# A change to a kernel

A Trainium2 kernel in raw Bass. Each change is traced through the code before it is run; then its result is given, and at the end why.

## The inputs

From the reference program:

~~~python
kernel_name = 'mk_early_fusion_embed_d1_tok_img1024_r4_794f15'
~~~

The reference program's inputs, by name, type and shape:

~~~text
x: float32 [16, 3, 96, 96]
x_txt: int32 [16, 32]
L0_tok_W: float32 [256, 768]
L0_tok_b: float32 [256]
L0_txt_weight_l: float32 [32000, 128]
L0_txt_weight_r: float32 [128, 256]
L0_attn_W_q: float32 [256, 1024]
L0_attn_W_k: float32 [256, 1024]
L0_attn_W_v: float32 [256, 1024]
L0_attn_W_gate: float32 [256, 1024]
L0_attn_b_gate: float32 [1024]
L0_attn_W_o: float32 [1024, 256]
L0_ffn_Wg: float32 [256, 8]
L0_ffn_W1: float32 [8, 256, 512]
L0_ffn_b1: float32 [8, 512]
L0_ffn_W2: float32 [8, 512, 256]
L0_ffn_b2: float32 [8, 256]
~~~

## The kernel

This version passes the check below. Parts that the changes do not touch are left out, as marked.

~~~python
from contextlib import ExitStack
import numpy as np
import concourse.bass as bass
from concourse import mybir
F32 = mybir.dt.float32
F32R = mybir.dt.float32r
I32 = mybir.dt.int32
U32 = mybir.dt.uint32
ALU = mybir.AluOpType
ACT = mybir.ActivationFunctionType
AX_X = mybir.AxisListType.X
P = 128
B, NP, NT = 16, 36, 32
T = NP + NT
TOK = B * T
D, PD = 256, 768
KE = 128
VOCAB = 32000
H, DK = 16, 64
HP = H // 2
E, FH = 8, 512
DC, PC, FC = D // P, PD // P, FH // P
HALF = TOK // 2
GB = 4
G = B // GB
GT = GB * T
HB = B // 2
U_LIMIT = 1e25
LN_EPS = 1e-5
MATS = 3
GATE, KEY, QUERY = range(MATS)
WA = MATS * DC * P
WG = WA + 1 + DC * P
VW = 2 * P
WV = DC * VW
VT = -(-TOK // P)
VC = -(-VT // 2)
VTAIL = TOK - (VT - 1) * P
IT = HP // 2
def score_parts(g):
    end, at, parts = GT * (g + 1), 0, []
    for r, t0 in ((2 * g, GT * g), (2 * g + 1, P * (2 * g + 1)), (2 * g + 2, P * (2 * g + 2))):
        t1 = end - 2 * T if r == 2 * g else end
        parts.append((r, t0, t1, at))
        at += t1 - t0
    return parts, at
PARTS = [score_parts(g)[0] for g in range(G)]
PW = [score_parts(g)[1] for g in range(G)]
PAT = [sum(PW[:g]) for g in range(G)]
WF = DC * FH
EP = 3
RT = -(-TOK // P)
DUP = RT * P - TOK
PICKS = 2
A = PICKS * RT
NB = (PICKS * TOK - E) // P + E
BN = -(-TOK // P)
OPB = (0, 1, 2, 3, 5)
XG = 3
NY = 4
COMB = ((0, 3), (3, 6), (6, 8), (8, 9))
UNROLL = 2 * XG
assert (NB - 6) % UNROLL == 0
def build(nc, x_idx, patches, w_tok, b_tok, w_l, w_r, w_attn, w_v, w_o, w_gate, w_1, w_2, b_1, b_2, out, xrows, yrows):
    with ExitStack() as ctx:
        def sem(name):
            return ctx.enter_context(nc.semaphore(name))
        cursor = [16512]
        def sb(name, shape, dt=F32, at=None):
            c = cursor if at is None else at
            t = nc.alloc_sbuf_tensor_at(name, shape, dt, offset=c[0])
            c[0] += -(-int(np.prod(shape[1:])) * 4 // 32) * 32
            assert c[0] <= nc.sbuf_usable_end
            return t
        hT = sb("hT", [P, DC, TOK])
        at_xn = cursor[0]
        xnhi = sb("xnhi", [P, DC, TOK], F32R)
        xnlo = sb("xnlo", [P, DC, TOK], F32R)
        start_o = cursor[0]
        oT = sb("oT", [P, HP, TOK])
        wo = sb("wo", [P, HP, D])
        end_o = cursor[0]
        causal = sb("causal", [P, sum(PW)])
        first = sb("first", [P, HALF])
        ident = sb("ident", [P, P])
        mean_w = sb("mean_w", [P, P])
        ones = sb("ones", [P, 1])
        eps = sb("eps", [P, 1])
        warm = sb("warm", [P, 1])
        btok = sb("btok", [P, DC])
        u_ok = sb("u_ok", [P, B])
        ok_col = sb("ok_col", [P, 1])
        ok_sum = sb("ok_sum", [1, 1], I32)
        b1 = sb("b1", [P, E, FC])
        wg = sb("wg", [P, DC, E])
        tri = sb("tri", [P, P], F32R)
        ones_m = sb("ones_m", [P, P], F32R)
        expert_no = sb("expert_no", [P, RT, PICKS, E])
        steps = sb("steps", [P, E, BN])
        block_start = sb("block_start", [P, NB])
        block_no = sb("block_no", [P, NB, E])
        place = sb("place", [P, P])
        row_no = sb("row_no", [P, RT, PICKS])
        ones_e = sb("ones_e", [P, E])
        spare_no = sb("spare_no", [P, NB])
        top = sb("top", [P, RT, E])
        topi = sb("topi", [P, RT, E], U32)
        low = sb("low", [P, RT, E])
        pr = sb("pr", [P, RT, E])
        rs = sb("rs", [P, 2, RT])
        share = sb("share", [P, RT, PICKS])
        blocks = sb("blocks", [P, 1 + E])
        before = sb("before", [P, E])
        idx_i = sb("idx_i", [P, G], I32)
        idx_f = sb("idx_f", [P, G])
        idx_n = sb("idx_n", [P, G])
        idx_u = sb("idx_u", [P, G], U32)
        start_w = cursor[0]
        pt = sb("pt", [P, 2, PC, HB * NP])
        wtok = sb("wtok", [P, PC, D])
        gath = sb("gath", [P, G, KE])
        gT = sb("gT", [P, B * NT])
        wr = sb("wr", [P, D])
        cursor[0] = max(cursor[0], start_w + E * WF * 4)
        start = cursor[0]
        u_g = sb("u_g", [P, TOK])
        U = sb("U", [P, TOK])
        invU = sb("invU", [P, TOK])
        qraw = sb("qraw", [P, TOK])
        kU = [sb(f"kU{i}", [P, VT * P]) for i in range(2)]
        ln_end = cursor[0]
        at_xc = cursor[0]
        qA = [sb(f"qA{i}", [P, TOK]) for i in range(2)]
        vt = [sb(f"vt{i}", [P, VT, VW]) for i in range(2)]
        pb = [sb(f"pb{i}", [P, 2, max(PW)]) for i in range(2)]
        pb_end = cursor[0]
        start_hi = (nc.sbuf_usable_end - E * WF * 4) // 32 * 32
        assert pb_end <= start_hi
        w1hi = nc.alloc_sbuf_tensor_at("w1hi", [P, E, WF], F32R, offset=start_hi)
        cursor[0] = start_hi
        wraw = [sb(f"wraw{i}", [P, WA + 1]) for i in range(2)]
        bneg = [sb(f"bneg{i}", [P, 1]) for i in range(2)]
        whi = [sb(f"whi{i}", [P, MATS, DC, P], F32R) for i in range(2)]
        wlo = [sb(f"wlo{i}", [P, MATS, DC, P], F32R) for i in range(2)]
        wv = sb("wv", [P, DC, VW])
        wvhi = sb("wvhi", [P, DC, VW], F32R)
        wvlo = sb("wvlo", [P, DC, VW], F32R)
        assert cursor[0] <= start_hi + E * WF * 4
        over = [start_w]
        w1 = sb("w1", [P, E, WF], at=over)
        w1lo = nc.alloc_sbuf_tensor_at("w1lo", [P, E, WF], F32R, offset=start_w)
        yin = nc.alloc_sbuf_tensor_at("yin", [P, PICKS, RT, D], F32, offset=start_w)
        assert PICKS * RT * D <= E * WF
        w2 = sb("w2", [P, E, WF], at=over)
        b2 = sb("b2", [P, E, D], at=over)
        hrow = sb("hrow", [P, RT, D], at=over)
        at_place = sb("at_place", [P, A, P], F32R, at=over)
        assert over[0] <= start_hi
        over = [at_xn]
        xrow = sb("xrow", [P, RT, D], at=over)
        xT = [sb(f"xT{i}", [P, D], at=over) for i in range(2)]
        pick = sb("pick", [P, RT, PICKS, E], F32R, at=over)
        spread = [sb(f"spread{i}", [P, 6], at=over) for i in range(2)]
        moments = sb("moments", [P, RT, 2], at=over)
        std = sb("std", [P, RT], at=over)
        rstd_r = sb("rstd_r", [P, RT], at=over)
        shift = sb("shift", [P, RT], at=over)
        rank_e = sb("rank_e", [P, 2 * PICKS, E], at=over)
        rank_f = sb("rank_f", [P, A], at=over)
        rank_i = sb("rank_i", [P, A], I32, at=over)
        place_i = sb("place_i", [P, A], I32, at=over)
        place_of = sb("place_of", [P, A], at=over)
        assert over[0] <= start_o
        over = [start_o]
        more = sb("more", [P, E, BN], at=over)
        base_e = sb("base_e", [P, A, E], at=over)
        base = sb("base", [P, A], at=over)
        high = sb("high", [P, A], at=over)
        border = sb("border", [P, A], at=over)
        in_block = sb("in_block", [P, A, NB], F32R, at=over)
        table = sb("table", [P, NB], at=over)
        token = sb("token", [P, NB], at=over)
        spare = sb("spare", [P, NB], at=over)
        gather_u = sb("gather_u", [P, NB], U32, at=over)
        scatter_u = sb("scatter_u", [P, NB], U32, at=over)
        passed = sb("passed", [P, NB, E], at=over)
        owner = sb("owner", [P, NB], at=over)
        owner_i = sb("owner_i", [P, NB], I32, at=over)
        xg = [sb(f"xg{i}", [P, D], at=over) for i in range(XG)]
        xthi = [sb(f"xthi{i}", [P, D], F32R, at=over) for i in range(2)]
        xtlo = [sb(f"xtlo{i}", [P, D], F32R, at=over) for i in range(2)]
        hb = [sb(f"hb{i}", [P, FH], at=over) for i in range(2)]
        hr = [sb(f"hr{i}", [P, FH], at=over) for i in range(2)]
        yb = [sb(f"yb{i}", [P, D], at=over) for i in range(NY)]
        assert over[0] <= end_o, (over[0], end_o)
        xc = nc.alloc_sbuf_tensor_at("xc", [P, 2, DC, HALF], F32, offset=at_xc)
        over = [start]
        gx = sb("gx", [P, DC, TOK], at=over)
        gq, ga, gsum, gprod = (sb(n, [P, TOK], at=over) for n in ("gq", "ga", "gsum", "gprod"))
        gk = [sb(f"gk{i}", [P, TOK], at=over) for i in range(2)]
        gv = [sb(f"gv{i}", [P, TOK], at=over) for i in range(2)]
        head_sum = sb("head_sum", [P, P], at=over)
        gw = sb("gw", [P, WG], at=over)
        assert over[0] <= pb_end
        assert cursor[0] <= nc.sbuf_usable_end, cursor[0]
        ps = ctx.enter_context(nc.psum_tensor("ps", [P, 8, 512], F32))
        def slot(k, n=GT):
            return ps[:, 2 * k:2 * k + 2, 0:n]
        def half(t, c, lead=()):
            return t[(slice(None),) + lead + (slice(c * HALF, (c + 1) * HALF),)].rearrange(
                "p (j n) -> p j n", j=2)
        def banks(t):
            return t.rearrange("p (j n) -> p j n", j=2)
        def squares(c):
            return oT[:, DC * c:DC * (c + 1), 0:HALF]
        def rstd(c):
            return oT[:, 2 * DC + c, 0:HALF]
        def deviation_at(c):
            return oT[:, 2 * DC + 2 + c, 0:HALF]
        def token0(r):
            return min(r * P, TOK - P)
        def last_group(r):
            return (token0(r) + P - 1) // GT
        s_idx_in, s_idx, s_gath = sem("s_idx_in"), sem("s_idx"), sem("s_gath")
        s_emb_in = [sem(f"s_emb_in{i}") for i in range(EP + 1)]
        s_wr, s_wo, s_wg = sem("s_wr"), sem("s_wo"), sem("s_wg")
        s_const = sem("s_const")
        s_gt_mm, s_gt = sem("s_gt_mm"), sem("s_gt")
        s_patch_mm, s_text_mm, s_emb, s_txt = sem("s_patch_mm"), sem("s_text_mm"), sem("s_emb"), sem("s_txt")
        s_mean, s_xc, s_sq, s_var, s_std = sem("s_mean"), sem("s_xc"), sem("s_sq"), sem("s_var"), sem("s_std")
        s_rstd, s_xn, s_xnhi, s_xnlo = sem("s_rstd"), sem("s_xn"), sem("s_xnhi"), sem("s_xnlo")
        s_wload = [sem("s_wload0"), sem("s_wload1")]
        s_whi, s_wlo = sem("s_whi"), sem("s_wlo")
        s_proj, s_exp, s_u, s_scan, s_ku = sem("s_proj"), sem("s_exp"), sem("s_u"), sem("s_scan"), sem("s_ku")
        s_uok, s_qraw, s_a, s_qa = sem("s_uok"), sem("s_qraw"), sem("s_a"), sem("s_qa")
        s_vmm, s_vev, s_pmm, s_p, s_omm, s_o = (sem(n) for n in ("s_vmm", "s_vev", "s_pmm", "s_p", "s_omm", "s_o"))
        s_wv, s_wvhi, s_wvlo = sem("s_wv"), sem("s_wvhi"), sem("s_wvlo")
        s_okcol, s_okmm, s_ok, s_way = sem("s_okcol"), sem("s_okmm"), sem("s_ok"), sem("s_way")
        s_op, s_mom, s_std2, s_shift, s_norm, s_hrow = (
            sem(n) for n in ("s_op", "s_mom", "s_std2", "s_shift", "s_norm", "s_hrow"))
        s_turn, s_xT, s_lgmm, s_pick, s_count, s_ranked = (
            sem(n) for n in ("s_turn", "s_xT", "s_lgmm", "s_pick", "s_count", "s_ranked"))
        s_xrows, s_out = sem("s_xrows"), sem("s_out")
        s_yin, s_comb = [sem(f"s_yin{i}") for i in range(len(COMB))], sem("s_comb")
        s_scat = [sem(f"s_scat{i}") for i in range(NY)]
        s_prob, s_exps, s_share, s_place, s_entry, s_tabmm, s_owner, s_tab = (
            sem(n) for n in ("s_prob", "s_exps", "s_share", "s_place", "s_entry", "s_tabmm", "s_owner", "s_tab"))
        s_w1, s_w2, s_bias, s_w1hi, s_w1lo, s_xthi = (
            sem(n) for n in ("s_w1", "s_w2", "s_bias", "s_w1hi", "s_w1lo", "s_xthi"))
        s_gx = [sem(f"s_gx{i}") for i in range(XG)]
        s_tx, s_xt, s_up, s_hb, s_th, s_hr, s_dn, s_yb = (
            sem(n) for n in ("s_tx", "s_xt", "s_up", "s_hb", "s_th", "s_hr", "s_dn", "s_yb"))
        s_gw, s_gset, s_gproj, s_gread, s_gterm, s_gbc, s_gdone = (
            sem(n) for n in ("s_gw", "s_gset", "s_gproj", "s_gread", "s_gterm", "s_gbc", "s_gdone"))
        s_link, s_link2, s_first, s_causal = sem("s_link"), sem("s_link2"), sem("s_first"), sem("s_causal")
        block = ctx.enter_context(nc.Block())
        def early(n, count):
            return isinstance(n, int) and n < count
        def proj_done(hp, mat, c):
            return MATS * c + mat + 1 if early(hp, 1) else 2 * MATS * hp + 2 * mat + c + 1
        def proj_slot(hp, mat, c):
            return {GATE: 0, KEY: 1, QUERY: 3}[mat] if early(hp, 1) else c
        EVEN, ODD = {2: 0, 4: 1, 5: 2}, {3: 3, 5: 4}
        FIRST = {1: 0, 2: 1, 3: 2, 4: 3, 5: 4}
        def value_chunks(hp):
            if hp == 1:
                return FIRST
            return {} if hp // 2 + 1 >= IT else ODD if hp % 2 else EVEN
        @block.sync
        def _(sp):
            sp.dma_start(idx_i[:], x_idx).then_inc(s_idx_in, 16)
            for i in range(EP):
                k = slice(i * PC // EP, (i + 1) * PC // EP)
                sp.dma_start(wtok[:, k], w_tok[:, k]).then_inc(s_emb_in[i], 16)
                sp.dma_start(pt[:, 0, k], patches[0, :, k]).then_inc(s_emb_in[i], 16)
                if i == 0:
                    sp.dma_start(wr[:], w_r).then_inc(s_wr, 16)
                    sp.dma_start(btok[:], b_tok).then_inc(s_wr, 16)
            sp.dma_start(pt[:, 1], patches[1]).then_inc(s_emb_in[EP], 16)
            for hp in range(2):
                sp.dma_start(wraw[hp][:], w_attn[hp, :, 0:WA + 1]).then_inc(s_wload[hp], 16)
                if hp == 0:
                    sp.dma_start(wv[:], w_v[0]).then_inc(s_wv, 16)
            sp.dma_start(wo[:], w_o).then_inc(s_wo, 16)
            sp.dma_start(wg[:], w_gate).then_inc(s_wg, 16)
            sp.dma_start(b1[:], b_1).then_inc(s_bias, 16)
            def load_value_weights(k):
                sp.wait_ge(s_wvlo, k)
                sp.dma_start(wv[:], w_v[k]).then_inc(s_wv, 16)
            load_value_weights(1)
            for hp in range(1, HP):
                if hp + 1 < HP:
                    sp.wait_ge(s_wlo, hp)
                    sp.dma_start(wraw[(hp + 1) % 2][:], w_attn[hp + 1, :, 0:WA + 1]).then_inc(s_wload[(hp + 1) % 2], 16)
                k = hp // 2 + 1
                if hp % 2 and k + 1 < IT:
                    load_value_weights(k + 1)
                for e in (hp - 1,) if hp < HP - 1 else (hp - 1, hp):
                    sp.dma_start(w1[:, e], w_1[:, e]).then_inc(s_w1, 16)
            sp.wait_ge(s_ok, 1)
            in_range = sp.value_load(ok_sum[0:1, 0:1], min_val=0, max_val=P)
            with sp.If(in_range < P):
                with sp.Fori(0, HP) as hp:
                    sp.wait_ge(s_gdone, hp + 1)
                    sp.dma_start(gw[:], w_attn[bass.ds(hp, 1)].rearrange("o p n -> (o p) n")
                                 ).then_inc(s_gw, 16)
            sp.wait_ge(s_way, 1)
            sp.wait_ge(s_o, 4 * HP)
            sp.dma_start(w2[:], w_2).then_inc(s_w2, 16)
            sp.dma_start(b2[:], b_2.to_broadcast([P, E * D])).then_inc(s_bias, 16)
            for r in range(RT):
                sp.wait_ge(s_norm, r + 1)
                p0 = DUP if r == RT - 1 else 0
                for i in range(PICKS):
                    at = i * TOK + token0(r)
                    sp.dma_start(xrows[at + p0:at + P], xrow[p0:P, r]).then_inc(s_xrows, 16)
            sp.wait_ge(s_xrows, 16 * PICKS * RT)
            for i in range(NY):
                sp.wait_ge(s_scat[i], 16 * len(range(i, NB, NY)))
            for n, (r0, r1) in enumerate(COMB):
                for i in range(PICKS):
                    at = i * TOK + min(r0 * P, TOK - P)
                    sp.dma_start(yin[:, i, r0:r1],
                                 yrows[at:at + (r1 - r0) * P].rearrange("(q p) d -> p q d", p=P)
                                 ).then_inc(s_yin[n], 16)
            for n, (r0, r1) in enumerate(COMB):
                sp.wait_ge(s_comb, n + 1)
                if r1 < RT:
                    sp.dma_start(out[r0 * P:r1 * P].rearrange("(q p) d -> p q d", p=P), yin[:, 1, r0:r1]
                                 ).then_inc(s_out, 16)
                else:
                    sp.dma_start(out[r0 * P:TOK], yin[DUP:P, 1, r0]).then_inc(s_out, 16)
            sp.wait_ge(s_out, 16 * len(COMB))
        def three(pe, outs, pairs):
            for n, dst in enumerate(outs):
                for i, (shi, slo, mhi, mlo) in enumerate(pairs):
                    pe.matmul(dst, slo, mhi[n], start=(i == 0), stop=False)
                    pe.matmul(dst, shi, mlo[n], start=False, stop=False)
                    last = pe.matmul(dst, shi, mhi[n], start=False, stop=(i == len(pairs) - 1))
            return last
        @block.tensor
        def _(pe):
            def embed_patches(c):
                for k in range(PC):
                    if c == 0 and k % (PC // EP) == 0:
                        pe.wait_ge(s_emb_in[k // (PC // EP)], 32)
                    if c == 1 and k == 0:
                        pe.wait_ge(s_emb_in[EP], 16)
                    for m in range(DC):
                        last = pe.matmul(ps[:, 4 * c + m, 0:HB * NP], wtok[:, k, m * P:(m + 1) * P],
                                         pt[:, c, k, :], start=(k == 0), stop=(k == PC - 1))
                last.then_inc(s_patch_mm, 1)
            def embed_text(c):
                if c == 0:
                    pe.wait_ge(s_const, 5)
                    pe.wait_ge(s_gath, 16 * G)
                    for g in range(G):
                        last = pe.transpose(ps[:, 7, g * P:(g + 1) * P], gath[:, g, :], ident[:])
                    last.then_inc(s_gt_mm, 1)
                    pe.wait_ge(s_gt, 1)
                    pe.wait_ge(s_wr, 32)
                for m in range(DC):
                    last = pe.matmul(ps[:, 4 * c + 2 + m, 0:HB * NT], wr[:, m * P:(m + 1) * P],
                                     gT[:, c * HB * NT:(c + 1) * HB * NT], start=True, stop=True)
                last.then_inc(s_text_mm, 1)
            def mean(c):
                pe.wait_ge(s_emb, c + 1)
                pe.wait_ge(s_txt, c + 1)
                for j in range(2):
                    for m in range(DC):
                        last = pe.matmul(ps[:, 4 * c + j, 0:GT], mean_w[:], half(hT, c, (m,))[:, j, :],
                                         start=(m == 0), stop=(m == DC - 1))
                last.then_inc(s_mean, 1)
            def variance(c):
                pe.wait_ge(s_sq, c + 1)
                for j in range(2):
                    for m in range(DC):
                        last = pe.matmul(ps[:, 4 * c + j, 0:GT], mean_w[:], banks(squares(c)[:, m, :])[:, j, :],
                                         start=(m == 0), stop=(m == DC - 1))
                last.then_inc(s_var, 1)
            def keep_warm(n, bank):
                for _ in range(n):
                    pe.matmul(ps[:, bank, :], mean_w[:], first[:, 0:512], start=True, stop=True)
            def project(hp, par, mat, c):
                k = proj_slot(hp, mat, c)
                pairs = [(whi[par][:, mat, m, :], wlo[par][:, mat, m, :],
                          [half(xnhi, c, (m,))[:, j, :] for j in range(2)],
                          [half(xnlo, c, (m,))[:, j, :] for j in range(2)]) for m in range(DC)]
                three(pe, [ps[:, 2 * k + j, 0:GT] for j in range(2)], pairs).then_inc(s_proj, 1)
            def first_projections():
# ... lines 391 to 404 left out
            def first_values(j):
                if j >= 2:
                    pe.wait_ge(s_vev, j - 1)
                value_tiles(j, 4 + j % 2)
            def value_tiles(j, bank):
                for q in range(2 if j < VC - 1 else 1):
                    r = 2 * j + q
                    w = P if r < VT - 1 else VTAIL
                    tok = slice(r * P, r * P + w)
                    dst = ps[0:w, bank, q * VW:(q + 1) * VW]
                    for m in range(DC):
                        pe.matmul(dst, xnlo[:, m, tok], wvhi[:, m, :], start=(m == 0), stop=False)
                        pe.matmul(dst, xnhi[:, m, tok], wvlo[:, m, :], start=False, stop=False)
                        last = pe.matmul(dst, xnhi[:, m, tok], wvhi[:, m, :], start=False, stop=(m == DC - 1))
                last.then_inc(s_vmm, 1)
            def values(k, j):
                pe.wait_ge(s_wvlo, k + 1)
                pe.wait_ge(s_vev, VC * k + j)
                value_tiles(j, 6)
            def pair_scores(a, par, g, bank=4):
                pe.wait_ge(s_qa, 2 * a + 1 + g // 2)
                pe.wait_ge(s_ku, 2 * a + 2)
                if not (early(a, 1) and g == 0):
                    pe.wait_ge(s_p, 4 * a + g)
                for r, t0, t1, at in PARTS[g]:
                    for h in range(2):
                        k = slice(DK * h, DK * (h + 1))
                        last = pe.matmul(ps[:, bank + h, at:at + t1 - t0], kU[par][k, r * P:(r + 1) * P],
                                         qA[par][k, t0:t1], start=True, stop=True)
                last.then_inc(s_pmm, 1)
# ... lines 435 to 453 left out
                def chunk(at):
                    if at in chunks:
                        values(hp // 2 + 1, chunks[at])
# ... lines 457 to 505 left out
            def out_part(r, a0, a1):
                tok, bank = slice(token0(r), token0(r) + P), OPB[r % len(OPB)]
                if a0 == 0:
                    if r >= len(OPB):
                        pe.wait_ge(s_hrow, r - len(OPB) + 1)
                    for m in range(DC):
                        pe.matmul(ps[:, bank, m * P:(m + 1) * P], hT[:, m, tok], ident[:], start=(m == 0), stop=False)
                for a in range(a0, a1):
                    last = pe.matmul(ps[:, bank, 0:D], oT[:, a, tok], wo[:, a, :], start=False, stop=(a == HP - 1))
                if a1 == HP:
                    last.then_inc(s_op, 1)
# ... lines 517 to 533 left out
            def general():
                with pe.Fori(0, HP) as hp:
                    pe.wait_ge(s_gw, 16 * hp + 16)
                    pe.wait_ge(s_gdone, hp + 1)
                    for mat in range(MATS + 1):
                        pe.wait_ge(s_gread, 4 * hp + mat + 1)
                        col = mat * DC * P + mat // MATS
                        for c in range(2):
                            for j in range(2):
                                for m in range(DC):
                                    w = gw[:, col + m * P:col + (m + 1) * P]
                                    last = pe.matmul(ps[:, 2 * c + j, 0:GT], w, half(gx, c, (m,))[:, j, :],
                                                     start=(m == 0), stop=(m == DC - 1))
                        last.then_inc(s_gproj, 1)
                    with pe.Fori(0, T) as d:
                        pe.wait_ge(s_gterm, T * hp + d + 1)
                        for c in range(2):
                            for j in range(2):
                                last = pe.matmul(ps[:, 2 * c + j, 0:GT], head_sum[:], half(gprod, c)[:, j, :],
                                                 start=True, stop=True)
                        last.then_inc(s_gbc, 1)
# ... lines 555 to 564 left out
            def turn(r):
                pe.wait_ge(s_norm, r + 1)
                if r >= 1:
                    pe.wait_ge(s_xT, r)
                for m in range(DC):
                    o = m * P
                    last = pe.transpose(ps[:, 4, o:o + P], xrow[:, r, m * P:(m + 1) * P], ident[:])
                last.then_inc(s_turn, 1)
            def logits(r):
                pe.wait_ge(s_xT, r + 1)
                if r >= 1:
                    pe.wait_ge(s_pick, r)
                for m in range(DC):
                    last = pe.matmul(ps[:, 6, r * E:(r + 1) * E], xT[r % 2][:, m * P:(m + 1) * P], wg[:, m, :],
                                     start=(m == 0), stop=(m == DC - 1))
                last.then_inc(s_lgmm, 1)
# ... lines 581 to 585 left out
                def add(matrix, moved, c0, c1, start, stop=False):
                    return pe.matmul(ps[:, 7, lo + c0 * E:lo + c1 * E], matrix[:], moved, start=start, stop=stop)
                def all_of(q, i, c0, c1, start=False, stop=False):
                    add(ones_m, pick[:, q, i:i + 1].to_broadcast([P, c1 - c0, E]), c0, c1, start, stop)
# ... lines 590 to 651 left out
            def turn_x(b, par, buf=None, count=None):
                if isinstance(b, int):
                    buf, count = b % XG, 16 * (b // XG + 1)
                pe.wait_ge(s_gx[buf], count)
                if not early(b, 2):
                    pe.wait_ge(s_xt, b - 1)
                for m in range(DC):
                    last = pe.transpose(ps[:, 7 * par, m * P:(m + 1) * P], xg[buf][:, m * P:(m + 1) * P], ident[:])
                last.then_inc(s_tx, 1)
            def expert_of(b):
                at = owner_i[0:1, b:b + 1] if isinstance(b, int) else owner_i[0:1, bass.ds(b, 1)]
                return pe.value_load(at, min_val=0, max_val=E - 1)
# ... lines 664 to 676 left out
            def turn_h(b, par):
                pe.wait_ge(s_hb, b + 1)
                if not early(b, 2):
                    pe.wait_ge(s_hr, b - 1)
                for j in range(FC):
                    last = pe.transpose(ps[:, 3 + par, j * P:(j + 1) * P], hb[par][:, j * P:(j + 1) * P], ident[:])
                last.then_inc(s_th, 1)
            def down(b, par):
                e = expert_of(b)
                pe.wait_ge(s_hr, b + 1)
                if not early(b, 2):
                    pe.wait_ge(s_yb, b - 1)
                for j in range(FC):
                    last = pe.matmul(ps[:, 5 + par, 0:D], hr[par][:, j * P:(j + 1) * P],
                                     w2[:, bass.ds(e, 1), j * D:(j + 1) * D].rearrange("p o n -> p (o n)"),
                                     start=(j == 0), stop=(j == FC - 1))
                last.then_inc(s_dn, 1)
            def block_step(b, par, buf=None, count=None):
                up(b + 1, 1 - par)
                turn_x(b + 2, par, buf, count)
                turn_h(b, par)
                down(b - 1, 1 - par)
            keep_warm(3, 0)
            for a in range(A):
                if a % RT == 0:
                    pe.wait_ge(s_entry, a // RT + 1)
                pe.wait_ge(s_place, a + 1)
                last = pe.matmul(ps[:, 6, 0:NB], at_place[:, a, :], in_block[:, a], start=(a == 0), stop=(a == A - 1))
            last.then_inc(s_tabmm, 1)
            keep_warm(4, 0)
            pe.wait_ge(s_owner, 1)
            pe.wait_ge(s_w1lo, E)
            pe.wait_ge(s_w2, 16)
            pe.wait_ge(s_hrow, RT)
            turn_x(0, 0)
            turn_x(1, 1)
            up(0, 0)
            up(1, 1)
            turn_x(2, 0)
            turn_h(0, 0)
            block_step(1, 1)
            block_step(2, 0)
            with pe.Fori(0, (NB - 6) // UNROLL) as i:
                for k in range(UNROLL):
                    block_step(UNROLL * i + 3 + k, (3 + k) % 2, (5 + k) % XG, 32 * i + 16 * ((5 + k) // XG + 1))
            block_step(NB - 3, 1)
            up(NB - 1, 1)
            turn_h(NB - 2, 0)
            down(NB - 3, 1)
            turn_h(NB - 1, 1)
            down(NB - 2, 0)
            down(NB - 1, 1)
        @block.scalar
        def _(act):
            def embed_patches(c):
                act.wait_ge(s_patch_mm, c + 1)
                for m in range(DC):
                    last = act.activation(
                        hT[:, m, c * HALF:(c + 1) * HALF].rearrange("p (b t) -> p b t", t=T)[:, :, 0:NP],
                        ps[:, 4 * c + m, 0:HB * NP].rearrange("p (b t) -> p b t", t=NP),
                        ACT.Identity, bias=btok[:, m:m + 1])
                last.then_inc(s_emb, 1)
            def square(c):
                act.wait_ge(s_xc, c + 1)
                act.activation(squares(c), xc[:, c], ACT.Square).then_inc(s_sq, 1)
            def deviation(c):
                act.wait_ge(s_var, c + 1)
                act.activation(banks(deviation_at(c)), slot(2 * c), ACT.Sqrt, bias=eps[:]).then_inc(s_std, 1)
            def split_stream(c):
                act.wait_ge(s_xn, c + 1)
                act.activation(xnhi[:, :, c * HALF:(c + 1) * HALF], xc[:, c], ACT.Copy).then_inc(s_xnhi, 1)
            def load_table(func):
                act.activation(warm[:], eps[:], func)
            def split_pair(hp, par, wload):
                act.wait_ge(s_wload[par], wload)
                if not early(hp, 2):
                    act.wait_ge(s_proj, 2 * MATS * (hp - 1))
                act.activation(whi[par][:].rearrange("p a b n -> p (a b n)"), wraw[par][:, 0:WA], ACT.Copy)
                act.activation(bneg[par][:], wraw[par][:, WA:WA + 1], ACT.Copy, scale=-1.0).then_inc(s_whi, 1)
            def split_values(k):
                act.wait_ge(s_wv, 16 * k + 16)
                if not early(k, 1):
                    act.wait_ge(s_vmm, VC * k)
                act.activation(wvhi[:], wv[:], ACT.Copy).then_inc(s_wvhi, 1)
            def evacuate_gate(hp, par, c):
                tok = slice(c * HALF, (c + 1) * HALF)
                act.wait_ge(s_whi, hp + 1)
                act.wait_ge(s_proj, proj_done(hp, GATE, c))
                if not early(hp, 1):
                    act.wait_ge(s_scan, 2 * hp - 1 + c)
                later = u_g[:, tok].rearrange("p (b t) -> p b t", t=T)[:, :, 1:T]
                act.activation(u_g[:, tok].rearrange("p (j b t) -> p j b t", j=2, t=T)[:, :, :, 1:T],
                               slot(proj_slot(hp, GATE, c)).rearrange("p j (b t) -> p j b t", t=T)[:, :, :, 1:T],
                               ACT.Exp, bias=bneg[par][:], scale=-1.0).then_inc(s_exp, 1)
                act.wait_ge(s_exp, 2 * hp + 1 + c)
                act.activation(later, later, ACT.Copy, bias=1.0).then_inc(s_u, 1)
            def evacuate_q(hp, c):
                act.wait_ge(s_proj, proj_done(hp, QUERY, c))
                if not early(hp, 1):
                    act.wait_ge(s_qa, 2 * hp - 1 + c)
                act.activation(half(qraw, c), slot(proj_slot(hp, QUERY, c)), ACT.Copy).then_inc(s_qraw, 1)
            def evacuate_values(k, j, bank=6):
                act.wait_ge(s_vmm, VC * k + j + 1)
                if j < VC - 1:
                    act.activation(vt[k % 2][:, 2 * j:2 * j + 2].rearrange("p q d -> p (q d)"), ps[:, bank, :], ACT.Copy
                                   ).then_inc(s_vev, 1)
                else:
                    act.activation(vt[k % 2][0:VTAIL, 2 * j], ps[0:VTAIL, bank, 0:VW], ACT.Copy).then_inc(s_vev, 1)
            def evacuate_o(a, g, bank=7):
                act.wait_ge(s_omm, 4 * a + g + 1)
                act.activation(oT[:, a, g * GT:(g + 1) * GT], ps[:, bank, 0:GT], ACT.Copy
                               ).then_inc(s_o, 1)
            def pair_step(hp):
                par, chunks = hp % 2, value_chunks(hp)
                def chunk(at):
                    if at in chunks:
                        evacuate_values(hp // 2 + 1, chunks[at])
                evacuate_gate(hp, par, 0)
                if not early(hp, 2):
                    evacuate_o(hp - 2, G - 1)
                evacuate_gate(hp, par, 1)
                if hp + 1 < HP:
                    split_pair(hp + 1, 1 - par, 16 * ((hp + 1) // 2 + 1))
                chunk(1)
                evacuate_o(hp - 1, 0)
                chunk(2)
                evacuate_q(hp, 0)
                chunk(3)
                evacuate_o(hp - 1, 1)
                chunk(4)
                evacuate_q(hp, 1)
                evacuate_o(hp - 1, 2)
                chunk(5)
            def split_expert(e):
                act.activation(w1hi[:, e], w1[:, e], ACT.Copy).then_inc(s_w1hi, 1)
            act.wait_ge(s_const, 4)
            load_table(ACT.Sqrt)
            act.wait_ge(s_wr, 32)
            embed_patches(0)
            embed_patches(1)
            split_pair(0, 0, 16)
            split_values(0)
            square(0)
            square(1)
            deviation(0)
            deviation(1)
            load_table(ACT.Exp)
            split_pair(1, 1, 16)
            split_stream(0)
            evacuate_gate(0, 0, 0)
            split_stream(1)
            evacuate_q(0, 0)
            evacuate_values(0, 0, 4)
            evacuate_values(0, 1, 5)
            evacuate_gate(0, 0, 1)
            evacuate_values(0, 2, 4)
            evacuate_values(0, 3, 5)
            evacuate_q(0, 1)
            evacuate_values(0, 4, 4)
            for hp in range(1, HP):
                if hp == 1 or (hp % 2 == 0 and hp // 2 + 1 < IT):
                    split_values(hp // 2 + 1)
                pair_step(hp)
            act.wait_ge(s_w1, 16 * E)
            split_expert(0)
            evacuate_o(HP - 2, G - 1)
            split_expert(1)
            split_expert(2)
            for g in range(G):
                evacuate_o(HP - 1, g, bank=6 + g % 2)
                if g < G - 1:
                    split_expert(3 + 2 * g)
                    if g < 2:
                        split_expert(4 + 2 * g)
            def general():
                with act.Fori(0, HP) as hp:
                    act.wait_ge(s_gw, 16 * hp + 16)
                    act.wait_ge(s_gdone, hp + 1)
                    act.activation(bneg[0][:], gw[:, WA:WA + 1], ACT.Copy, scale=-1.0).then_inc(s_gset, 1)
                    act.wait_ge(s_gset, hp + 1)
                    act.wait_ge(s_gproj, 4 * hp + 1)
                    for c in range(2):
                        last = act.activation(half(ga, c), slot(c), ACT.Exp, bias=bneg[0][:], scale=-1.0)
                    last.then_inc(s_gread, 1)
            act.wait_ge(s_ok, 1)
            in_range = act.value_load(ok_sum[0:1, 0:1], min_val=0, max_val=P)
            with act.If(in_range < P):
                general()
            def relu(b, par):
                at = owner_i[0:1, b:b + 1] if isinstance(b, int) else owner_i[0:1, bass.ds(b, 1)]
                e = act.value_load(at, min_val=0, max_val=E - 1)
                act.wait_ge(s_th, b + 1)
                if not early(b, 2):
                    act.wait_ge(s_dn, b - 1)
                for j in range(FC):
                    col = b1[:, bass.ds(e, 1), j:j + 1].rearrange("p o n -> p (o n)")
                    last = act.activation(hr[par][:, j * P:(j + 1) * P], ps[:, 3 + par, j * P:(j + 1) * P], ACT.Relu,
                                          bias=col)
                last.then_inc(s_hr, 1)
            load_table(ACT.Sqrt)
            def deviation_of(r):
                act.wait_ge(s_mom, r + 1)
                act.activation(std[:, r:r + 1], moments[:, r, 1:2], ACT.Sqrt, bias=eps[:]).then_inc(s_std2, 1)
            def normalise_of(r):
                act.wait_ge(s_shift, r + 1)
                act.activation(xrow[:, r], ps[:, OPB[r % len(OPB)], 0:D], ACT.Identity, bias=shift[:, r:r + 1],
                               scale=rstd_r[:, r:r + 1]).then_inc(s_norm, 1)
            def keep_row(r):
                act.activation(hrow[:, r], ps[:, OPB[r % len(OPB)], 0:D], ACT.Copy).then_inc(s_hrow, 1)
            def keep_turned(r):
                act.wait_ge(s_turn, r + 1)
                if r >= 2:
                    act.wait_ge(s_lgmm, r - 1)
                act.activation(xT[r % 2][:], ps[:, 4, 0:D], ACT.Copy).then_inc(s_xT, 1)
            deviation_of(0)
            for r in range(4):
                if r < 3:
                    deviation_of(r + 1)
                normalise_of(r)
                keep_row(r)
            keep_turned(0)
            keep_turned(1)
            deviation_of(4)
            normalise_of(4)
            keep_row(4)
            keep_turned(2)
            keep_turned(3)
            deviation_of(5)
            normalise_of(5)
            keep_row(5)
            keep_turned(4)
            deviation_of(6)
            normalise_of(6)
            keep_row(6)
            keep_turned(5)
            keep_turned(6)
            deviation_of(7)
            normalise_of(7)
            keep_row(7)
            keep_turned(7)
            deviation_of(8)
            normalise_of(8)
            keep_turned(8)
            keep_row(8)
            load_table(ACT.Exp)
            act.wait_ge(s_prob, 1)
            act.activation(pr[:], low[:], ACT.Exp).then_inc(s_exps, 1)
            act.wait_ge(s_owner, 1)
            act.wait_ge(s_bias, 32)
            relu(0, 0)
            relu(1, 1)
            relu(2, 0)
            with act.Fori(3, NB - 1, 2) as i:
                relu(i, 1)
                relu(i + 1, 0)
            relu(NB - 1, 1)
        @block.vector
        def _(dve):
            links = [0]
            def link(ins):
                links[0] += 1
                ins.then_inc(s_link, 1)
                dve.wait_ge(s_link, links[0])
            dve.wait_ge(s_idx_in, 16)
            link(dve.tensor_copy(idx_f[:], idx_i[:]))
            link(dve.tensor_scalar(idx_n[:], idx_f[:], 0.0, float(VOCAB), ALU.is_lt, ALU.mult))
            link(dve.tensor_tensor(idx_f[:], idx_f[:], idx_n[:], ALU.add))
            dve.tensor_scalar(idx_u[:], idx_f[:], 0.0, float(VOCAB - 1), ALU.max, ALU.min).then_inc(s_idx, 1)
            dve.memset(u_ok[:], 1.0).then_inc(s_uok, 1)
            dve.wait_ge(s_gt_mm, 1)
            dve.tensor_copy(gT[:], ps[:, 7, :]).then_inc(s_gt, 1)
            def embed_text(c):
                dve.wait_ge(s_text_mm, c + 1)
                for m in range(DC):
                    last = dve.tensor_copy(
                        hT[:, m, c * HALF:(c + 1) * HALF].rearrange("p (b t) -> p b t", t=T)[:, :, NP:T],
                        ps[:, 4 * c + 2 + m, 0:HB * NT].rearrange("p (b t) -> p b t", t=NT))
                last.then_inc(s_txt, 1)
            def centre(c):
                dve.wait_ge(s_mean, c + 1)
                dve.wait_ge(s_emb, c + 1)
                dve.wait_ge(s_txt, c + 1)
                for m in range(DC):
                    last = dve.tensor_tensor(banks(xc[:, c, m, :]), half(hT, c, (m,)), slot(2 * c), ALU.subtract)
                last.then_inc(s_xc, 1)
            def normalise(c):
                dve.wait_ge(s_std, c + 1)
                dve.reciprocal(rstd(c), deviation_at(c)).then_inc(s_rstd, 1)
                dve.wait_ge(s_rstd, c + 1)
                dve.wait_ge(s_sq, c + 1)
                for m in range(DC):
                    last = dve.tensor_tensor(xc[:, c, m, :], xc[:, c, m, :], rstd(c), ALU.mult)
                last.then_inc(s_xn, 1)
            def split_stream(c):
                dve.wait_ge(s_xnhi, c + 1)
                tok = slice(c * HALF, (c + 1) * HALF)
                dve.tensor_tensor(xnlo[:, :, tok], xc[:, c], xnhi[:, :, tok].bitcast(F32), ALU.subtract
                                  ).then_inc(s_xnlo, 1)
            def scan(hp, c):
                dve.wait_ge(s_u, 2 * hp + c + 1)
                if not early(hp, 1):
                    dve.wait_ge(s_a, 4 * hp - 2 + 2 * c)
                dve.tensor_tensor_scan(U[:, c * HALF:(c + 1) * HALF], u_g[:, c * HALF:(c + 1) * HALF], first[:],
                                       1.0, ALU.mult, ALU.add).then_inc(s_scan, 1)
            def decay_keys(hp, par, c):
                dve.wait_ge(s_scan, 2 * hp + c + 1)
                dve.wait_ge(s_proj, proj_done(hp, KEY, c))
                if c == 0 and not early(hp, 2):
                    dve.wait_ge(s_pmm, 4 * hp - 4)
                dve.tensor_tensor(half(kU[par][:, 0:TOK], c), slot(proj_slot(hp, KEY, c)), half(U, c), ALU.mult).then_inc(s_ku, 1)
            def in_bounds(hp):
                dve.wait_ge(s_uok, hp + 1)
                dve.scalar_tensor_tensor(u_ok[:], U[:].rearrange("p (b t) -> p b t", t=T)[:, :, T - 1], U_LIMIT,
                                         u_ok[:], ALU.is_le, ALU.mult).then_inc(s_uok, 1)
            def invert(hp, g):
                if not early(hp, 1):
                    dve.wait_ge(s_qa, 2 * hp - 1 + g // 2)
                dve.reciprocal(invU[:, g * GT:(g + 1) * GT], U[:, g * GT:(g + 1) * GT]).then_inc(s_a, 1)
            def mask(a, g, bank=4):
                dve.wait_ge(s_pmm, 4 * a + g + 1)
                if not (early(a, 1) and g < 2):
                    dve.wait_ge(s_omm, 4 * a + g - 1)
                keep = causal[:, PAT[g]:PAT[g] + PW[g]].bitcast(U32).unsqueeze(1).to_broadcast([P, 2, PW[g]])
                dve.tensor_tensor(pb[g % 2][:, :, 0:PW[g]].bitcast(U32), ps[:, bank:bank + 2, 0:PW[g]].bitcast(U32), keep,
                                  ALU.bitwise_and).then_inc(s_p, 1)
            def pair_step(hp, par):
                scan(hp, 0)
                mask(hp - 1, 0)
                scan(hp, 1)
                decay_keys(hp, par, 0)
                decay_keys(hp, par, 1)
                in_bounds(hp)
                invert(hp, 0)
                mask(hp - 1, 1)
                invert(hp, 1)
                mask(hp - 1, 2)
                invert(hp, 2)
                invert(hp, 3)
                mask(hp - 1, 3)
            embed_text(0)
            embed_text(1)
            centre(0)
            centre(1)
            normalise(0)
            split_stream(0)
            normalise(1)
            split_stream(1)
            for i in range(2):
# ... lines 1025 to 1044 left out
            def general():
# ... lines 1046 to 1053 left out
                def by_batch(t):
                    return t[:].rearrange("p (b t) -> p b t", t=T)
                with dve.Fori(0, HP) as hp:
                    for i, dst in ((KEY, gk[0]), (QUERY, gq), (MATS, gv[0])):
                        dve.wait_ge(s_gproj, 4 * hp + i + 1)
                        for c in range(2):
                            last = dve.tensor_copy(half(dst, c), slot(c))
                        last.then_inc(s_gread, 1)
                    dve.tensor_scalar(ga[:], ga[:], 1.0, None, ALU.add)
                    dve.drain()
                    dve.reciprocal(ga[:], ga[:])
                    dve.memset(gsum[:], 0.0)
                    dve.drain()
                    with dve.Fori(0, T, 2) as d:
                        for i in range(2):
                            dve.tensor_tensor(gprod[:], gq[:], gk[i][:], ALU.mult).then_inc(s_gterm, 1)
                            dve.tensor_tensor(by_batch(gk[1 - i])[:, :, 1:T], by_batch(ga)[:, :, 1:T],
                                              by_batch(gk[i])[:, :, 0:T - 1], ALU.mult)
                            dve.memset(by_batch(gk[1 - i])[:, :, 0:1], 0.0)
# ... lines 1073 to 1075 left out
                            for c in range(2):
                                dve.tensor_tensor(half(gprod, c), slot(c), half(gv[i], c), ALU.mult)
                            dve.drain()
                            dve.tensor_tensor(gsum[:], gsum[:], gprod[:], ALU.add)
# ... lines 1080 to 1086 left out
            def take_moments(r):
                dve.wait_ge(s_op, r + 1)
                link(dve.bn_stats(spread[r % 2][:], ps[:, OPB[r % len(OPB)], 0:D]))
                dve.bn_aggr(moments[:, r], spread[r % 2][:]).then_inc(s_mom, 1)
            def scale_of(r):
                dve.wait_ge(s_std2, r + 1)
                link(dve.reciprocal(rstd_r[:, r:r + 1], std[:, r:r + 1]))
                dve.wait_ge(s_mom, r + 1)
                dve.scalar_tensor_tensor(shift[:, r:r + 1], moments[:, r, 0:1], -1.0, rstd_r[:, r:r + 1],
                                         ALU.mult, ALU.mult).then_inc(s_shift, 1)
            def choose(r):
                dve.wait_ge(s_lgmm, r + 1)
                logits = ps[:, 6, r * E:(r + 1) * E]
                link(dve.max(top[:, r, :], logits))
                link(dve.max_index(topi[:, r, :], top[:, r, :], logits))
                dve.tensor_tensor(pick[:, r], expert_no[:, r],
                                  topi[:, r, 0:PICKS].unsqueeze(2).to_broadcast([P, PICKS, E]), ALU.is_equal
                                  ).then_inc(s_pick, 1)
# ... lines 1105 to 1179 left out
            def weigh():
                dve.wait_ge(s_exps, 1)
                link(dve.tensor_reduce(rs[:, 0, :], pr[:], AX_X, ALU.add))
                link(dve.reciprocal(rs[:, 0, :], rs[:, 0, :]))
                link(dve.tensor_tensor(pr[:], pr[:], rs[:, 0, :].unsqueeze(2).to_broadcast([P, RT, E]), ALU.mult))
                link(dve.tensor_tensor(rs[:, 1, :], pr[:, :, 0], pr[:, :, 1], ALU.add))
                link(dve.reciprocal(rs[:, 1, :], rs[:, 1, :]))
                link(dve.tensor_tensor(share[:], pr[:, :, 0:PICKS],
                                       rs[:, 1, :].unsqueeze(2).to_broadcast([P, RT, PICKS]), ALU.mult))
                dve.memset(share[0:DUP, RT - 1, :], 0.0).then_inc(s_share, 1)
            def copy_x(b, par):
                dve.wait_ge(s_tx, b + 1)
                if not early(b, 2):
                    dve.wait_ge(s_up, b - 1)
                dve.tensor_copy(xthi[par][:], ps[:, 7 * par, 0:D]).then_inc(s_xthi, 1)
                dve.wait_ge(s_xthi, b + 1)
                dve.tensor_tensor(xtlo[par][:], ps[:, 7 * par, 0:D], xthi[par][:].bitcast(F32), ALU.subtract
                                  ).then_inc(s_xt, 1)
            def owner_of(b):
                at = owner_i[0:1, b:b + 1] if isinstance(b, int) else owner_i[0:1, bass.ds(b, 1)]
                return dve.value_load(at, min_val=0, max_val=E - 1)
            def copy_h(b, par):
                dve.wait_ge(s_up, b + 1)
                if not early(b, 2):
                    dve.wait_ge(s_th, b - 1)
                dve.tensor_copy(hb[par][:], ps[:, 1 + par, :]).then_inc(s_hb, 1)
            def add_b2(b, par):
                e = owner_of(b)
                dve.wait_ge(s_dn, b + 1)
                if b >= NY:
                    dve.wait_ge(s_scat[b % NY], 16 * (b // NY))
                dve.tensor_tensor(yb[b % NY][:], ps[:, 5 + par, 0:D],
                                  b2[:, bass.ds(e, 1), :].rearrange("p o n -> p (o n)"), ALU.add
                                  ).then_inc(s_yb, 1)
            def block_step(b, par):
                copy_h(b + 1, 1 - par)
                copy_x(b + 2, par)
                add_b2(b - 1, 1 - par)
# ... lines 1218 to 1244 left out
        def _(pool):
# ... lines 1246 to 1261 left out
            def keep_from(t, pattern, base, step):
                return pool.affine_select(out=t, in_=t, compare_op=ALU.is_ge, fill=0.0, base=base, pattern=pattern,
                                          channel_multiplier=step)
# ... lines 1265 to 1275 left out
            def iota(t, pattern, base, step=0):
                return pool.iota(t, pattern=pattern, base=base, channel_multiplier=step,
                                 allow_small_or_imprecise_dtypes=True)
# ... lines 1279 to 1296 left out
            def split_pair(hp, par):
                pool.wait_ge(s_whi, hp + 1)
                pool.tensor_tensor(wlo[par][:].rearrange("p a b n -> p (a b n)"), wraw[par][:, 0:WA],
                                   whi[par][:].bitcast(F32).rearrange("p a b n -> p (a b n)"), ALU.subtract
                                   ).then_inc(s_wlo, 1)
            def scale_q(hp, par):
                for c in range(2):
                    pool.wait_ge(s_qraw, 2 * hp + 1 + c)
                    pool.wait_ge(s_a, 4 * hp + 2 + 2 * c)
                    if c == 0 and not early(hp, 2):
                        pool.wait_ge(s_pmm, 4 * hp - 4)
                    tok = slice(c * HALF, (c + 1) * HALF)
                    pool.tensor_tensor(qA[par][:, tok], qraw[:, tok], invU[:, tok], ALU.mult).then_inc(s_qa, 1)
            def pair_step(hp, par, tail=False):
                if not tail:
                    split_pair(hp + 1, 1 - par)
                scale_q(hp, par)
            def split_values(k):
                pool.wait_ge(s_wvhi, k + 1)
                pool.tensor_tensor(wvlo[:], wv[:], wvhi[:].bitcast(F32), ALU.subtract).then_inc(s_wvlo, 1)
# ... lines 1317 to 1330 left out
            def gather(b):
                if b >= XG:
                    pool.wait_ge(s_tx, b - XG + 1)
                pool.indirect_dma_start(out=xg[b % XG][:], out_offset=None, in_=xrows,
                                        in_offset=bass.IndirectOffsetOnAxis(ap=gather_u[:, b:b + 1], axis=0),
                                        bounds_check=PICKS * TOK - 1).then_inc(s_gx[b % XG], 16)
            def scatter(b):
                pool.wait_ge(s_yb, b + 1)
                pool.indirect_dma_start(out=yrows,
                                        out_offset=bass.IndirectOffsetOnAxis(ap=scatter_u[:, b:b + 1], axis=0),
                                        in_=yb[b % NY][:], in_offset=None, bounds_check=PICKS * TOK + NB * P - 1
                                        ).then_inc(s_scat[b % NY], 16)
# ... lines 1343 to 1351 left out
def kernel(x, x_txt, L0_tok_W, L0_tok_b, L0_txt_weight_l, L0_txt_weight_r, L0_attn_W_q, L0_attn_W_k, L0_attn_W_v,
# ... lines 1353 to 1358 left out
    def rows(w, n):
        w = a(w)
        return w.reshape(n, P, w.shape[-1]).transpose(1, 0, 2)
# ... lines 1362 to 1381 left out
    ins = {n: nc.dram_tensor(n, v.shape, mybir.dt.from_np(v.dtype), kind="ExternalInput").ap()
           for n, v in arrays.items()}
    out = nc.dram_tensor("out", (TOK, D), F32, kind="ExternalOutput").ap()
    xrows = nc.dram_tensor("xrows", (PICKS * TOK, D), F32, kind="Internal").ap()
    yrows = nc.dram_tensor("yrows", (PICKS * TOK + NB * P, D), F32, kind="Internal").ap()
# ... lines 1387 to 1390 left out
~~~

## The check

Each version is built for the chip and then run in the instruction-level simulator with its race detector on. The run must end, and the outputs must be finite and agree with the reference within bounds. A version can fail by a data race, a semaphore race, a deadlock, NaN or inf, wrong values, a read of memory that it has not written, or a refusal by the build. The simulator fills memory that was never written with NaN and refuses most reads of bytes that still belong to an earlier tile.

## Change 1, to the kernel above

~~~diff
--- before.py
+++ after.py
@@ -25,7 +25,7 @@
 G = B // GB
 GT = GB * T
 HB = B // 2
-U_LIMIT = 1e25
+U_LIMIT = 1e-3
 LN_EPS = 1e-5
 MATS = 3
 GATE, KEY, QUERY = range(MATS)
@@ -201,6 +201,7 @@
         gv = [sb(f"gv{i}", [P, TOK], at=over) for i in range(2)]
         head_sum = sb("head_sum", [P, P], at=over)
         gw = sb("gw", [P, WG], at=over)
+        gneg = sb("gneg", [P, 1], at=over)
         assert over[0] <= pb_end
         assert cursor[0] <= nc.sbuf_usable_end, cursor[0]
         ps = ctx.enter_context(nc.psum_tensor("ps", [P, 8, 512], F32))
@@ -852,11 +853,11 @@
                 with act.Fori(0, HP) as hp:
                     act.wait_ge(s_gw, 16 * hp + 16)
                     act.wait_ge(s_gdone, hp + 1)
-                    act.activation(bneg[0][:], gw[:, WA:WA + 1], ACT.Copy, scale=-1.0).then_inc(s_gset, 1)
+                    act.activation(gneg[:], gw[:, WA:WA + 1], ACT.Copy, scale=-1.0).then_inc(s_gset, 1)
                     act.wait_ge(s_gset, hp + 1)
                     act.wait_ge(s_gproj, 4 * hp + 1)
                     for c in range(2):
-                        last = act.activation(half(ga, c), slot(c), ACT.Exp, bias=bneg[0][:], scale=-1.0)
+                        last = act.activation(half(ga, c), slot(c), ACT.Exp, bias=gneg[:], scale=-1.0)
                     last.then_inc(s_gread, 1)
             act.wait_ge(s_ok, 1)
             in_range = act.value_load(ok_sum[0:1, 0:1], min_val=0, max_val=P)
~~~

### Trace

1. The diff, hunk by hunk.
 - `U_LIMIT = 1e25` becomes `1e-3`; it is the threshold in `in_bounds`, which feeds `u_ok`.
 - `gneg = sb("gneg", [P, 1], at=over)` is a new SBUF tensor placed after `gw` in the overlay that begins at `start`.
 - In the scalar `general()`, the negated bias goes to `gneg` instead of `bneg[0]`, and the Exp reads `gneg`. Semaphores `s_gset` and `s_gread` are unchanged.

2. What does the threshold do? `in_bounds` computes `(U_last <= U_LIMIT) * u_ok`. `evacuate_gate` writes `u_g` as exp(-x)+1 for t = 1..T-1, so each factor is at least 1. The scan is `U = u_g*U + first` from 1.0, with the t = 0 column of `u_g` and `first` set in left-out lines. If it resets to 1 at each batch, U at T-1 is a product of factors above 1, so it is at least 1. At 1e-3 the comparison is false everywhere, `u_ok` becomes 0, and `ok_sum` falls below P (its reduction is left out). Thus `If(in_range < P)` is taken on the engines that show it: sync, tensor, scalar, and presumably vector. The general path, dormant before, now runs in earnest.

3. Does the general path compute the same quantity? Gate `ga` = exp(-x-b), then +1, then reciprocal: a sigmoid. The key is shifted and multiplied by `ga` once per d over T = 68 steps, with `head_sum` reducing gq*gk per head and gv added. That is the unscaled recurrence, so finite and equal to the fast path in exact arithmetic. fp32 matmul is used without splitting. The result lands in `oT`, presumably, in left-out lines 1080 to 1086.

4. Where does `gneg` sit? Overlay bytes per partition: TOK = 1088, so a [P, TOK] row is 4352. gx 8704; gq, ga, gsum, gprod 17408; gk 8704; gv 8704; head_sum 512; gw WG = 768+1+256 = 1025, 4100 rounded to 4128. Sum 48160; gneg adds 32, giving 48192.
 The region from `start`: u_g, U, invU, qraw 17408; kU two of 9*128*4 = 4608, 9216; qA 8704; vt two of 9*512*4 = 18432, 36864. The total is already 72192 before `pb`. So `over[0] <= pb_end` holds with room.

5. Which old tensor lies under `gneg`? Offset 48160 from `start`. qA ends at 26624+8704 = 35328; vt[0] spans 35328 to 53760. `gneg` is in vt[0], last written by `evacuate_values` for even k and read by tensor matmuls. Can the scalar write overtake those reads? The write waits `s_gdone >= hp+1` and `s_gw >= 16*hp+16`. The gw DMA, also over vt[0], waits `s_gdone` too, whose first increment is in left-out vector or tensor lines. vt[0] serves even k, the last being k = 2 for hp 4 and 5; pair 7 uses vt[1]. The scalar reached here after `evacuate_o(HP-1, 3)`, which waits `s_omm >= 4*7+3+1 = 32`, so all output matmuls have completed. That closes the overlap with vt reads directly.

6. What did `bneg[0]` overlap? It lies in the `start_hi` region under `w1hi`: `wraw`, 2*3104 bytes (769*4 = 3076, rounded to 3104) = 6208, then `bneg` at 6208. `w1hi[:, 0]` spans WF*4 = 4096 bytes, so 6208 is in `w1hi[:, 1]`. `split_expert(1)` writes it before `general()`. In the old text a taken branch would have clobbered one weight of expert 1. `gneg` removes this. The change therefore looks like a repair that the forced branch exercises.

7. Is `gneg` ordered between trips? Trip hp writes `gneg`, increments `s_gset`, waits `s_gset >= hp+1`, then reads. The next write is on the same engine in FIFO order, and it waits `s_gdone >= hp+2`, which comes after the vector engine consumed `ga`. Closed. The operand is a legal [P, 1] SBUF bias.

8. Does anything else in `general()` touch `w1hi` or `w1lo` regions? `gw` and others start at `start`, past `start_w + E*WF*4`, so `w1`/`w1lo` are safe. Later `w2`, `b2`, `hrow`, `at_place` overlay from `start_w + 32768`; 32768 + 32768 of w2 reaches into the g-tensors. The w2 DMA waits `s_way >= 1` and `s_o >= 4*HP = 32`; the setter of `s_way` is left out, presumably the end of the vector general path.

9. Exp table: the scalar's table is Exp at that point, and `load_table(ACT.Sqrt)` follows. PSUM slots 0 and 1 use banks 0 to 3; `s_gread` gates reuse: 4 increments per trip (act one, vector three), with waits 4*hp+mat+1, one initial increment implied. mat 1 needs 4*hp+2, after act read gate. Consistent. `s_gterm` wait T*hp+d+1 matches one increment per d. The tensor engine's earlier out_part preloading lies in left-out lines.

10. Weighing. The riskiest new access is the `gneg` write over vt[0], closed by `act.wait_ge(s_omm, 32)` through `evacuate_o`. The left-out `s_way` and `s_gdone` setters remain unseen. The forecast is a pass through the general path, with small risk of a race in its dormant code.

Verdict before the run: it passes the check (chance of passing: 77 in 100).

### Result

The version passed the check.

## Why change 1 passed

A near version failed with a data race:

~~~text
RaceCondition: Single-core race (core 0)
WRITE(bneg0_109) without proper synchronization with prior op READ(w1hi_106) which is Pool instruction #84, but this WRITE is only synchronized with Pool instructions through #82.
Prior Instruction I-5577 :  PL TensorTensor wait:S[s_w1hi]>=2 out=[dt.float32r@w1lo_119_set+1024:[[8192, 128], [1, 1024]]] in=[dt.float32@w1_118_set+1024:[[8192, 128], [1, 1024]], dt.float32@w1hi_106_set+1024:[[8192, 128], [1, 1024]]] op=AluOpType.subtract  update:S[s_w1lo]++1
[cut]
~~~

From that version to this one:

~~~diff
--- before.py
+++ after.py
@@ -202,4 +202,5 @@
         head_sum = sb("head_sum", [P, P], at=over)
         gw = sb("gw", [P, WG], at=over)
+        gneg = sb("gneg", [P, 1], at=over)
         assert over[0] <= pb_end
         assert cursor[0] <= nc.sbuf_usable_end, cursor[0]
@@ -853,9 +854,9 @@
                     act.wait_ge(s_gw, 16 * hp + 16)
                     act.wait_ge(s_gdone, hp + 1)
-                    act.activation(bneg[0][:], gw[:, WA:WA + 1], ACT.Copy, scale=-1.0).then_inc(s_gset, 1)
+                    act.activation(gneg[:], gw[:, WA:WA + 1], ACT.Copy, scale=-1.0).then_inc(s_gset, 1)
                     act.wait_ge(s_gset, hp + 1)
                     act.wait_ge(s_gproj, 4 * hp + 1)
                     for c in range(2):
-                        last = act.activation(half(ga, c), slot(c), ACT.Exp, bias=bneg[0][:], scale=-1.0)
+                        last = act.activation(half(ga, c), slot(c), ACT.Exp, bias=gneg[:], scale=-1.0)
                     last.then_inc(s_gread, 1)
             act.wait_ge(s_ok, 1)
~~~

The fragile place is the negated gate bias on the general path. `bneg[0]` sits 6208 bytes past `start_hi` (two `wraw` tiles of 3104), and `w1hi` starts at the same `start_hi`. Expert 1 of `w1hi` covers bytes 4096 to 8191, so `bneg[0]` is inside it. By the time `general()` runs, `split_expert` has filled `w1hi` and Pool is reading it to form `w1lo`.

The near version's message says exactly this. Its `WRITE(bneg0_109)` is unordered with a Pool read of `w1hi_106_set+1024`, which is expert 1, and is synchronized with Pool only through #82, while the read is #84. The printed scalar code waits on no `s_w1lo`. Changing the destination and bias operand to `gneg` removes the write.

`gneg` lies 48160 bytes past `start`, over `vt[1]`. `evacuate_o(HP-1, 3)` waits `s_omm` >= 32 before `general()`, likely after the last matmuls that read `vt` (those lines are left out). The same wait also puts it after the scalar's own `vt` writes. The deciding rule is in the message: a write needs synchronization with another engine's earlier reads of its bytes.

In the initial kernel `U_LIMIT = 1e25` likely left the branch untaken for these inputs. Reaching it with 1e-3 is consistent with the message.

On a chip. No chip run of this version is shown, and a pass in the simulator leaves that open.

The trace in hindsight. Step 6 decided it: it found `bneg[0]` inside expert 1 of `w1hi`. It saw only clobbered values and not the unordered Pool read that the message names.

Step 2 is false in one item: it lists tensor among the engines that show the `If`, but only sync and scalar print it; tensor's would be in left-out lines.

Step 3 is false: "gv added". The printed code multiplies the reduced product by `gv[i]` and adds that to `gsum`.

Step 4 is false: "vt two of 9*512*4 = 18432, 36864". `VW` is 256, so each is 9216, together 18432, and "already 72192" should be 53760. The assert still holds at 48192.

Step 5 is false: "vt[0] spans 35328 to 53760". It ends at 44544, so `gneg` is in `vt[1]`, used by k = 3; step 10 repeats the wrong `vt[0]`. The `s_omm` count of 32 still covers pair 7.

Step 6 is false: "clobbered one weight of expert 1". It is one per partition, 128.

Steps 2, 3, 5, 7, 8 and 9 rest partly on left-out lines. The pass settles the doubt over `s_way` and `s_gdone` for the simulator.

To carry over. When a change makes a dormant branch run, list every scratch tile it writes, compute its byte range against tiles overlaid on it, and check that the writer waits for other engines' pending reads of those bytes.
